# First version of a five-layer leaky-tanh recurrence as a wavefront over layers with hand-placed semaphores, PSUM-resident scaled state, split float32r matmuls and per-engine runtime loops

A Trainium2 kernel in raw Bass, reviewed for correctness before it was run.

## The reference

~~~python
import numpy as np
import jax
import jax.numpy as jnp
def _softmax(x, axis=-1):
    return jax.nn.softmax(x, axis=axis)
def _gelu(x):
    return jax.nn.gelu(x, approximate=True)
def _silu(x):
    return jax.nn.silu(x)
def _sigmoid(x):
    return jax.nn.sigmoid(x)
def _layernorm(x, axis=-1, eps=1e-05):
    m = jnp.mean(x, axis=axis, keepdims=True)
    v = jnp.var(x, axis=axis, keepdims=True)
    return (x - m) / jnp.sqrt(v + eps)
def _scatter_add(tgt, idx, src, axis=0):
    return tgt.at[idx].add(src)
def _segment_sum(src, seg, n):
    return jax.ops.segment_sum(src, seg, n)
kernel_name = 'mk_rec_standalone_d1_rec_r8_05ec71'
def setup_inputs(seed: int=0):
    np.random.seed(seed)
    _w = jnp.asarray
    def _rec_inputs():
        import jax
        import jax.numpy as jnp
        _rk = jax.random.key(seed)
        r_x = -0.000520686 + 1.00062 * jax.random.normal(jax.random.fold_in(_rk, 1), (2048, 256), jnp.float32)
        return r_x
    r_x = _rec_inputs()
    def _L0_rec_setup():
        import jax, jax.numpy as jnp
        import numpy as np
        B, IN, H, OUT, L = (1024, 256, 256, 128, 5)
        ALPHA = 0.5
        key = jax.random.key(seed)
        ks = jax.random.split(key, 8)
        s_in = 1.0 / np.sqrt(IN)
        s_h = 1.0 / np.sqrt(H)
        return {'x': jax.random.normal(ks[0], (B, IN), jnp.float32), 'W_in': jax.random.uniform(ks[1], (H, IN), jnp.float32, -s_in, s_in), 'b_in': jax.random.uniform(ks[2], (H,), jnp.float32, -s_in, s_in), 'Ws': jax.random.normal(ks[3], (L, H, H), jnp.float32) * (0.7 / np.sqrt(H)), 'bs': jax.random.uniform(ks[4], (L, H), jnp.float32, -s_h, s_h), 'scales': jnp.ones((L,), jnp.float32), 'W_head': jax.random.uniform(ks[5], (OUT, H), jnp.float32, -s_h, s_h), 'b_head': jax.random.uniform(ks[6], (OUT,), jnp.float32, -s_h, s_h), 'steps': 30}
    _L0_rec_all = _L0_rec_setup()
    _L0_rec_in = {k: v for k, v in _L0_rec_all.items() if k in ('W_in', 'b_in', 'Ws', 'bs', 'scales', 'W_head', 'b_head')}
    del _L0_rec_all
    return {'r_x': r_x, 'L0_rec_W_in': _L0_rec_in['W_in'], 'L0_rec_b_in': _L0_rec_in['b_in'], 'L0_rec_Ws': _L0_rec_in['Ws'], 'L0_rec_bs': _L0_rec_in['bs'], 'L0_rec_scales': _L0_rec_in['scales'], 'L0_rec_W_head': _L0_rec_in['W_head'], 'L0_rec_b_head': _L0_rec_in['b_head']}
def reference(r_x, L0_rec_W_in, L0_rec_b_in, L0_rec_Ws, L0_rec_bs, L0_rec_scales, L0_rec_W_head, L0_rec_b_head):
    import jax
    import jax.numpy as jnp
    def _L0_rec_ref(x, W_in, b_in, Ws, bs, scales, W_head, b_head, steps):
        import jax, jax.numpy as jnp
        import numpy as np
        B, IN, H, OUT, L = (1024, 256, 256, 128, 5)
        ALPHA = 0.5
        x_emb = x @ W_in.T + b_in
        Wsc = Ws * scales[:, None, None]
        h0 = jnp.zeros((L, x.shape[0], H), x.dtype)
        def step(h, _):
            pre = jnp.concatenate([x_emb[None], h[:-1]], axis=0)
            tgt = jnp.tanh(jnp.einsum('lbi,loi->lbo', pre, Wsc) + bs[:, None, :])
            h_new = (1.0 - ALPHA) * h + ALPHA * tgt
            return (h_new, None)
        h_final, _ = jax.lax.scan(step, h0, None, length=steps)
        return h_final[-1] @ W_head.T + b_head
    y = _L0_rec_ref(r_x, L0_rec_W_in, L0_rec_b_in, L0_rec_Ws, L0_rec_bs, L0_rec_scales, L0_rec_W_head, L0_rec_b_head, 30)
    return y
_drawn_inputs = setup_inputs
def setup_inputs(seed=0):
    import zlib
    import numpy as np
    out = dict(_drawn_inputs(seed))
    spreads = {'L0_rec_scales': (1.0, 0.2)}
    factors = {}
    for name, (base, spread) in spreads.items():
        noise = np.random.default_rng([zlib.crc32(name.encode()), seed]).standard_normal(out[name].shape)
        drawn = base * np.exp(spread * noise) if base else spread * noise
        out[name] = jnp.asarray(drawn.astype(out[name].dtype))
    for name, factor in factors.items():
        out[name] = (out[name] * factor).astype(out[name].dtype)
    return out
~~~

## The kernel

A first version; none has passed the check yet.

The kernel runs 30 steps of a five-layer leaky tanh network on 2048 rows, in four chunks of 512 columns. Layer 0 has a constant target, so its state is a ramp times `t0`, and the input-independent first steps of the other layers are done once on single columns. The pre-activation of each of layers 2 to 4 accumulates in its own pair of PSUM banks: targets are scaled by rising powers of two (`UP`), and the tanh undoes that with `DOWN`. Every large matmul is three float32r passes over high and low parts. The engines walk a diagonal wavefront, with runtime loops for the steady part and unrolled seams that overlap the end of one chunk with the start of the next.

~~~python
from contextlib import ExitStack
import concourse.bass as bass
from concourse import mybir
def leaky_tanh_stack(nc: bass.Bass, x, W_in, b_in, Ws, bs, scales, W_head, b_head, y):
    f32, f32r = mybir.dt.float32, mybir.dt.float32r
    ALU, ACT = mybir.AluOpType, mybir.ActivationFunctionType
    P = 128
    ROWS, IN = x.shape
    L, H, _ = Ws.shape
    OUT = W_head.shape[0]
    STEPS = 30
    HB = H // P
    CH = 512
    NCH = ROWS // CH
    TPC = CH // P
    LAST = L - 1
    WAVES = STEPS - LAST
    SEAM = 4
    assert IN == H and OUT == P and LAST == 4 and WAVES % 2 == 0 and SEAM % 2 == 0
    HALF = 0.5
    UP = [2.0 ** (w - WAVES + 1) for w in range(WAVES)]
    DOWN = [2.0 ** (WAVES - 2 - w) for w in range(WAVES)]
    RAMP = [1.0 - 2.0 ** -(w + 1) for w in range(WAVES)]
    ctx = ExitStack()
    with ctx:
        def sb(name, shape, dt=f32):
            return ctx.enter_context(nc.sbuf_tensor(name, shape, dt))
        def sem(name):
            return ctx.enter_context(nc.semaphore(name))
        ident = sb("ident", [P, P])
        w_rows = sb("w_rows", [P, L + 1, HB, H])
        head_rows = sb("head_rows", [P, H])
        bias_rows = sb("bias_rows", [(L + 1) * HB, P])
        bias = sb("bias", [P, L + 1, HB])
        b_head_all = sb("b_head_all", [P, OUT])
        mat_scale = sb("mat_scale", [P, L + 1])
        w_hi = sb("w_hi", [P, L + 1, HB, H], f32r)
        w_lo = sb("w_lo", [P, L + 1, HB, H], f32r)
        w_full = sb("w_full", [P, L + 1, HB, H])
        head_hi = sb("head_hi", [P, HB, OUT], f32r)
        head_lo = sb("head_lo", [P, HB, OUT], f32r)
        x_rows = sb("x_rows", [P, ROWS // P, IN])
        u_sb = sb("u_sb", [P, NCH, HB * CH])
        up_tab = sb("up_tab", [P, WAVES])
        down_tab = sb("down_tab", [P, WAVES])
        ramp_tab = sb("ramp_tab", [P, WAVES])
        g_col = sb("g_col", [P, LAST, HB])
        z_col = sb("z_col", [P, LAST, HB])
        t_col = sb("t_col", [P, LAST, HB])
        h_col = sb("h_col", [P, LAST, HB])
        tgt = [None] + [sb(f"tgt{l}", [P, 2, HB, CH]) for l in range(1, L)]
        t_hi = [None] + [sb(f"t_hi{l}", [P, 2, HB, CH], f32r) for l in range(1, LAST)]
        t_lo = [None] + [sb(f"t_lo{l}", [P, 2, HB, CH], f32r) for l in range(1, LAST)]
        xT_hi, xT_lo, e_hi, e_lo, t0_hi, t0_lo = t_hi[1], t_lo[1], t_hi[2], t_lo[2], t_hi[3], t_lo[3]
        t0 = tgt[3]
        g4 = sb("g4", [P, HB, CH])
        h4_hi = sb("h4_hi", [P, HB, CH], f32r)
        h4_lo = sb("h4_lo", [P, HB, CH], f32r)
        y_sb = sb("y_sb", [P, TPC, OUT])
        ps = ctx.enter_context(nc.psum_tensor("ps", [P, 8, CH], f32))
        Z_BANK = {2: 2, 3: 4, 4: 6}
        HEAD_BANK, COL_BANK = 0, 1
        XT_BANK, EMB_BANK, T0_BANK, U_BANK = 0, 2, 4, 6
        W_BANK = [2, 4, 6, 3, 5, 7]
        HEADT_BANK, BIAS_BANK = 0, 1
        w_in_sb = [sem(f"w_in_sb{m}") for m in range(L + 1)]
        head_in_sb = sem("head_in_sb")
        bias_in_sb = sem("bias_in_sb")
        scale_in_sb = sem("scale_in_sb")
        b_head_in_sb = sem("b_head_in_sb")
        x_in_sb = [sem(f"x_in_sb{c}") for c in range(NCH)]
        y_stored = sem("y_stored")
        ident_zeroed = sem("ident_zeroed")
        ident_ready = sem("ident_ready")
        const_ready = sem("const_ready")
        tab_step = sem("tab_step")
        bias_T = sem("bias_T")
        bias_ready = sem("bias_ready")
        w_T = sem("w_T")
        w_hi_done = sem("w_hi_done")
        w_full_done = sem("w_full_done")
        w_lo_done = sem("w_lo_done")
        col_mm = sem("col_mm")
        col_z = sem("col_z")
        col_t = sem("col_t")
        col_g = sem("col_g")
        h_col_ready = sem("h_col_ready")
        xT_mm = sem("xT_mm")
        xT_hi_done = sem("xT_hi_done")
        xT_done = sem("xT_done")
        emb_mm = sem("emb_mm")
        e_hi_done = sem("e_hi_done")
        e_done = sem("e_done")
        t0_mm = sem("t0_mm")
        t0_tanh = sem("t0_tanh")
        t0_hi_done = sem("t0_hi_done")
        t0_done = sem("t0_done")
        u_mm = sem("u_mm")
        u_done = sem("u_done")
        tanh_done = [None] + [sem(f"tanh_done{l}") for l in range(1, L)]
        hi_part = [None] + [sem(f"hi_part{l}") for l in range(1, LAST)]
        first_done = sem("first_done")
        split_done = [None] + [sem(f"split_done{l}") for l in range(1, LAST)]
        sum_done = sem("sum_done")
        mm_done = {l: sem(f"mm_done{l}") for l in range(2, L)}
        h4_hi_done = sem("h4_hi_done")
        h4_done = sem("h4_done")
        y_mm = sem("y_mm")
        y_done = sem("y_done")
        def three_passes(out, weights_hi, weights_lo, moving_hi, moving_lo, o):
            return passes(out, weights_hi, weights_lo, moving_hi, moving_lo, o, True)
        def passes(out, weights_hi, weights_lo, moving_hi, moving_lo, o, start):
            cols = slice(o * P, (o + 1) * P)
            ops = []
            for k in range(HB):
                ops += [(weights_hi[:, k, cols], moving_lo[:, k, :]), (weights_hi[:, k, cols], moving_hi[:, k, :]),
                        (weights_lo[:, k, cols], moving_hi[:, k, :])]
            for i, (w, v) in enumerate(ops):
                last = nc.tensor.matmul(out, w, v, start=(start and i == 0), stop=(i == len(ops) - 1),
                                        skip_group_check=True)
            return last
        def wave_number(c, w):
            return c * WAVES + w
        block = ctx.enter_context(nc.Block())
        @block.sync
        def _(sp):
            sp.dma_start(w_rows[:, 0], W_in.rearrange("(b p) i -> p b i", p=P)).then_inc(w_in_sb[0], 16)
            for m in range(1, L + 1, 2):
                sp.dma_start(w_rows[:, m], Ws[m - 1].rearrange("(b p) i -> p b i", p=P)).then_inc(w_in_sb[m], 16)
            sp.dma_start(head_rows[:], W_head).then_inc(head_in_sb, 16)
            for c in range(0, NCH, 2):
                sp.dma_start(x_rows[:, c * TPC:(c + 1) * TPC, :],
                             x[c * CH:(c + 1) * CH, :].rearrange("(n p) i -> p n i", p=P)).then_inc(x_in_sb[c], 16)
            sp.dma_start(b_head_all[:], b_head.rearrange("(a o) -> a o", a=1).broadcast_to([P, OUT])
                         ).then_inc(b_head_in_sb, 16)
            for c in range(NCH):
                sp.wait_ge(y_done, c + 1)
                sp.dma_start(y[c * CH:(c + 1) * CH, :].rearrange("(n p) o -> p n o", p=P),
                             y_sb[:]).then_inc(y_stored, 16)
            sp.wait_ge(y_stored, 16 * NCH)
        @block.gpsimd
        def _(pool):
            nc.gpsimd.memset(ident[:], 0.0).then_inc(ident_zeroed, 1)
            pool.wait_ge(ident_zeroed, 1)
            nc.gpsimd.affine_select(out=ident[:], in_=ident[:], compare_op=ALU.not_equal, fill=1.0, base=0,
                                    pattern=[[-1, P]], channel_multiplier=1).then_inc(ident_ready, 1)
        @block.tensor
        def _(pe):
            pe.wait_ge(ident_ready, 1)
            pe.wait_ge(bias_in_sb, 32)
            NB = (L + 1) * HB
            nc.tensor.transpose(ps[:, BIAS_BANK, 0:NB], bias_rows[:], ident[0:NB, 0:NB]).then_inc(bias_T, 1)
            for m in range(L + 1):
                pe.wait_ge(w_in_sb[m], 16)
                for k in range(HB):
                    for o in range(HB):
                        at = k * H + o * P
                        last = nc.tensor.transpose(ps[:, W_BANK[m], at:at + P],
                                                   w_rows[:, m, o, k * P:(k + 1) * P], ident[:])
                last.then_inc(w_T, 1)
            pe.wait_ge(head_in_sb, 16)
            for k in range(HB):
                last = nc.tensor.transpose(ps[:, HEADT_BANK, k * OUT:(k + 1) * OUT],
                                           head_rows[:, k * P:(k + 1) * P], ident[:])
            last.then_inc(w_T, 1)
            pe.wait_ge(bias_ready, 1)
            pe.wait_ge(w_full_done, LAST - 1)
            for r in range(1, LAST):
                pe.wait_ge(col_t, 1) if r == 1 else pe.wait_ge(col_g, r - 1)
                for l in range(r + 1, LAST + 1):
                    for o in range(HB):
                        at = (l - 1) * HB + o
                        for k in range(HB):
                            last = nc.tensor.matmul(ps[:, COL_BANK, at:at + 1],
                                                    w_full[:, 1 + l, k, o * P:(o + 1) * P],
                                                    g_col[:, l - 2, k:k + 1], start=(k == 0), stop=(k == HB - 1))
                last.then_inc(col_mm, 1)
            def transpose_x(c):
                pe.wait_ge(x_in_sb[c], 16)
                if c == 0:
                    pe.wait_ge(w_lo_done, L + 2)
                    pe.wait_ge(col_z, LAST - 1)
                else:
                    pe.wait_ge(xT_done, c)
                for k in range(HB):
                    for n in range(TPC):
                        last = nc.tensor.transpose(ps[:, XT_BANK + k, n * P:(n + 1) * P],
                                                   x_rows[:, c * TPC + n, k * P:(k + 1) * P], ident[:])
                last.then_inc(xT_mm, 1)
            def product(c, m, bank, ready, free, hi, lo, done):
                pe.wait_ge(ready, c + 1)
                if c == 0:
                    pe.wait_ge(w_hi_done, L + 2)
                    pe.wait_ge(w_lo_done, L + 2)
                else:
                    pe.wait_ge(free, c)
                for o in range(HB):
                    last = three_passes(ps[:, bank + o, :], w_hi[:, m], w_lo[:, m], hi[:, c % 2], lo[:, c % 2], o)
                last.then_inc(done, 1)
            for s in range(NCH + 3):
                if 0 <= s - 3:
                    product(s - 3, 2, U_BANK, t0_done, u_done, t0_hi, t0_lo, u_mm)
                if 0 <= s - 2 < NCH:
                    product(s - 2, 1, T0_BANK, e_done, t0_tanh, e_hi, e_lo, t0_mm)
                if 0 <= s - 1 < NCH:
                    product(s - 1, 0, EMB_BANK, xT_done, e_done, xT_hi, xT_lo, emb_mm)
                if s < NCH:
                    transpose_x(s)
            def layer(l, c, w, first, parity):
                n = wave_number(c, w)
                pe.wait_ge(split_done[l - 1], n + 1)
                for o in range(HB):
                    if not (isinstance(n, int) and n == 0):
                        pe.wait_ge(tanh_done[l], 2 * n + o - 1)
                    elif o == 0:
                        pe.wait_ge(u_done, NCH)
                    passes(ps[:, Z_BANK[l] + o, :], w_hi[:, 1 + l], w_lo[:, 1 + l], t_hi[l - 1][:, parity],
                           t_lo[l - 1][:, parity], o, first).then_inc(mm_done[l], 1)
            def seam(prev, nxt):
                for i in range(SEAM):
                    for l in range(2, L):
                        w = i - (l - 2)
                        if w >= 0 and nxt is not None:
                            layer(l, nxt, w, w == 0, w % 2)
                        elif w < 0 and prev is not None:
                            layer(l, prev, w + WAVES, False, w % 2)
                if prev is not None:
                    pe.wait_ge(h4_done, prev + 1)
                    if not (isinstance(prev, int) and prev == 0):
                        pe.wait_ge(y_done, prev)
                    for n in range(TPC):
                        rows = slice(n * P, (n + 1) * P)
                        ops = []
                        for k in range(HB):
                            ops += [(h4_hi[:, k, rows], head_lo[:, k, :]), (h4_hi[:, k, rows], head_hi[:, k, :]),
                                    (h4_lo[:, k, rows], head_hi[:, k, :])]
                        for j, (a, b) in enumerate(ops):
                            last = nc.tensor.matmul(ps[:, HEAD_BANK, n * OUT:(n + 1) * OUT], a, b,
                                                    start=(j == 0), stop=(j == len(ops) - 1))
                    last.then_inc(y_mm, 1)
            def steady(c):
                with pe.Fori(SEAM, WAVES - 1, 2) as m:
                    for i in range(2):
                        for l in range(2, L):
                            layer(l, c, m + (i - (l - 2)), False, (i - (l - 2)) % 2)
            seam(None, 0)
            with pe.Fori(0, NCH - 1) as c:
                steady(c)
                seam(c, c + 1)
            steady(NCH - 1)
            seam(NCH - 1, None)
        @block.scalar
        def _(act):
            act.dma_start(bias_rows[0:HB, :], b_in.rearrange("(b p) -> b p", p=P)).then_inc(bias_in_sb, 16)
            act.dma_start(bias_rows[HB:(L + 1) * HB, :],
                          bs.rearrange("l (b p) -> (l b) p", p=P)).then_inc(bias_in_sb, 16)
            act.dma_start(mat_scale[:, 1:L + 1], scales.rearrange("(a l) -> a l", a=1).broadcast_to([P, L])
                          ).then_inc(scale_in_sb, 16)
            for m in range(2, L + 1, 2):
                act.dma_start(w_rows[:, m], Ws[m - 1].rearrange("(b p) i -> p b i", p=P)).then_inc(w_in_sb[m], 16)
            for c in range(1, NCH, 2):
                act.dma_start(x_rows[:, c * TPC:(c + 1) * TPC, :],
                              x[c * CH:(c + 1) * CH, :].rearrange("(n p) i -> p n i", p=P)).then_inc(x_in_sb[c], 16)
            act.wait_ge(bias_T, 1)
            nc.scalar.copy(bias[:].rearrange("p m b -> p (m b)"), ps[:, BIAS_BANK, 0:(L + 1) * HB]).then_inc(bias_ready, 1)
            act.wait_ge(bias_ready, 1)
            nc.scalar.activation(g_col[:], bias[:, 2:L + 1, :], ACT.Tanh).then_inc(col_t, 1)
            act.wait_ge(scale_in_sb, 16)
            act.wait_ge(const_ready, 1)
            for m in range(L + 1):
                act.wait_ge(w_T, m + 1)
                nc.scalar.mul(w_hi[:, m].rearrange("p k o -> p (k o)"), ps[:, W_BANK[m], :],
                              mat_scale[:, m:m + 1]).then_inc(w_hi_done, 1)
                if m >= 3:
                    nc.scalar.mul(w_full[:, m].rearrange("p k o -> p (k o)"), ps[:, W_BANK[m], :],
                                  mat_scale[:, m:m + 1]).then_inc(w_full_done, 1)
            act.wait_ge(w_T, L + 2)
            nc.scalar.copy(head_hi[:].rearrange("p k o -> p (k o)"),
                           ps[:, HEADT_BANK, 0:HB * OUT]).then_inc(w_hi_done, 1)
            for r in range(1, LAST):
                act.wait_ge(col_z, r)
                nc.scalar.activation(t_col[:, r:LAST, :], z_col[:, r:LAST, :], ACT.Tanh).then_inc(col_t, 1)
            def embed(c):
                act.wait_ge(emb_mm, c + 1)
                if c >= 2:
                    act.wait_ge(t0_mm, c - 1)
                for o in range(HB):
                    nc.scalar.activation(e_hi[:, c % 2, o, :], ps[:, EMB_BANK + o, :], ACT.Identity,
                                         bias=bias[:, 0, o:o + 1]).then_inc(e_hi_done, 1)
            def target0(c):
                act.wait_ge(t0_mm, c + 1)
                if c >= 2:
                    act.wait_ge(t0_done, c - 1)
                for o in range(HB):
                    last = nc.scalar.activation(t0[:, c % 2, o, :], ps[:, T0_BANK + o, :], ACT.Tanh,
                                                bias=bias[:, 1, o:o + 1])
                last.then_inc(t0_tanh, 1)
            def keep_u(c):
                act.wait_ge(u_mm, c + 1)
                nc.scalar.copy(u_sb[:, c, :], ps[:, U_BANK:U_BANK + HB, :].rearrange("p b n -> p (b n)")
                               ).then_inc(u_done, 1)
            for s in range(NCH + 2):
                if 0 <= s - 2:
                    keep_u(s - 2)
                if 0 <= s - 1 < NCH:
                    target0(s - 1)
                if s < NCH:
                    embed(s)
            address = act.alloc_register("address")
            def taken_after_wait(value, least, most):
                act.reg_mov(address, value)
                return act.snap(address, min_val=least, max_val=most)
            def layer(l, c, w, parity):
                n = wave_number(c, w)
                freed = sum_done if l == LAST else split_done[l]
                for o in range(HB):
                    if l > 1:
                        act.wait_ge(mm_done[l], 2 * n + o + 1)
                    if o == 0 and not (isinstance(n, int) and n < 2):
                        act.wait_ge(freed, n - 1)
                    if l == 1:
                        at = c if isinstance(c, int) else taken_after_wait(c, 0, NCH - 1)
                        source = u_sb[:, bass.ds(at, 1), o * CH:(o + 1) * CH].rearrange("p a n -> p (a n)")
                    else:
                        source = ps[:, Z_BANK[l] + o, :]
                    if isinstance(w, int):
                        scale = RAMP[w] if l == 1 else DOWN[w]
                    else:
                        at = taken_after_wait(w, 1, WAVES - 1)
                        scale = (ramp_tab if l == 1 else down_tab)[:, bass.ds(at, 1)]
                    nc.scalar.activation(tgt[l][:, parity, o, :], source, ACT.Tanh, bias=bias[:, 1 + l, o:o + 1],
                                         scale=scale).then_inc(tanh_done[l], 1)
            def seam(prev, nxt):
                for i in range(SEAM):
                    for l in range(1, L):
                        w = i - (l - 1)
                        c, v = (nxt, w) if w >= 0 else (prev, w + WAVES)
                        if c is not None:
                            layer(l, c, v, v % 2)
            def steady(c):
                with act.Fori(SEAM, WAVES - 1, 2) as m:
                    for i in range(2):
                        for l in range(1, L):
                            layer(l, c, m + (i - (l - 1)), (i - (l - 1)) % 2)
            act.wait_ge(u_done, NCH)
            seam(None, 0)
            act.wait_ge(tab_step, 3)
            with act.Fori(0, NCH - 1) as c:
                steady(c)
                seam(c, c + 1)
            steady(NCH - 1)
            seam(NCH - 1, None)
        @block.vector
        def _(dve):
            nc.vector.memset(mat_scale[:, 0:1], 1.0).then_inc(const_ready, 1)
            for w in range(WAVES):
                last = nc.vector.memset(up_tab[:, w:w + 1], UP[w])
            last.then_inc(tab_step, 1)
            for w in range(WAVES):
                last = nc.vector.memset(down_tab[:, w:w + 1], DOWN[w])
            last.then_inc(tab_step, 1)
            for w in range(WAVES):
                last = nc.vector.memset(ramp_tab[:, w:w + 1], RAMP[w])
            last.then_inc(tab_step, 1)
            dve.wait_ge(const_ready, 1)
            dve.wait_ge(scale_in_sb, 16)
            for m in range(L + 1):
                dve.wait_ge(w_hi_done, m + 1)
                if m >= 3:
                    dve.wait_ge(w_full_done, m - 2)
                nc.vector.scalar_tensor_tensor(
                    out=w_lo[:, m].rearrange("p k o -> p (k o)"), in0=ps[:, W_BANK[m], :], scalar=mat_scale[:, m:m + 1],
                    in1=w_hi[:, m].rearrange("p k o -> p (k o)").bitcast(f32), op0=ALU.mult,
                    op1=ALU.subtract).then_inc(w_lo_done, 1)
            dve.wait_ge(w_hi_done, L + 2)
            nc.vector.tensor_tensor(head_lo[:].rearrange("p k o -> p (k o)"), ps[:, HEADT_BANK, 0:HB * OUT],
                                    head_hi[:].rearrange("p k o -> p (k o)").bitcast(f32),
                                    ALU.subtract).then_inc(w_lo_done, 1)
            dve.wait_ge(bias_ready, 1)
            for r in range(1, LAST):
                dve.wait_ge(col_mm, r)
                nc.vector.scalar_tensor_tensor(
                    out=z_col[:, r:LAST, :].rearrange("p l b -> p (l b)"), in0=ps[:, COL_BANK, r * HB:LAST * HB],
                    scalar=HALF, in1=bias[:, r + 2:L + 1, :].rearrange("p l b -> p (l b)"), op0=ALU.mult,
                    op1=ALU.add).then_inc(col_z, 1)
                dve.wait_ge(col_t, r + 1)
                nc.vector.scalar_tensor_tensor(out=g_col[:, r:LAST, :], in0=g_col[:, r:LAST, :], scalar=HALF,
                                               in1=t_col[:, r:LAST, :], op0=ALU.mult, op1=ALU.add).then_inc(col_g, 1)
            dve.wait_ge(col_g, LAST - 1)
            nc.vector.tensor_scalar(h_col[:], g_col[:], HALF, None, ALU.mult).then_inc(h_col_ready, 1)
            def split_x(c):
                dve.wait_ge(xT_mm, c + 1)
                if c >= 2:
                    dve.wait_ge(emb_mm, c - 1)
                both = ps[:, XT_BANK:XT_BANK + HB, :]
                nc.vector.tensor_copy(xT_hi[:, c % 2], both).then_inc(xT_hi_done, 1)
                dve.wait_ge(xT_hi_done, c + 1)
                nc.vector.tensor_tensor(xT_lo[:, c % 2], both, xT_hi[:, c % 2].bitcast(f32),
                                        ALU.subtract).then_inc(xT_done, 1)
            def split_embedding(c):
                for o in range(HB):
                    dve.wait_ge(e_hi_done, HB * c + o + 1)
                    last = nc.vector.scalar_tensor_tensor(
                        out=e_lo[:, c % 2, o, :], in0=ps[:, EMB_BANK + o, :], scalar=bias[:, 0, o:o + 1],
                        in1=e_hi[:, c % 2, o, :].bitcast(f32), op0=ALU.add, op1=ALU.subtract)
                last.then_inc(e_done, 1)
            def split_t0(c):
                dve.wait_ge(t0_tanh, c + 1)
                if c >= 2:
                    dve.wait_ge(u_mm, c - 1)
                nc.vector.tensor_copy(t0_hi[:, c % 2], t0[:, c % 2]).then_inc(t0_hi_done, 1)
                dve.wait_ge(t0_hi_done, c + 1)
                nc.vector.tensor_tensor(t0_lo[:, c % 2], t0[:, c % 2], t0_hi[:, c % 2].bitcast(f32),
                                        ALU.subtract).then_inc(t0_done, 1)
            for s in range(NCH + 2):
                if 0 <= s - 2:
                    split_t0(s - 2)
                if 0 <= s - 1 < NCH:
                    split_embedding(s - 1)
                if s < NCH:
                    split_x(s)
            dve.wait_ge(h_col_ready, 1)
            dve.wait_ge(tab_step, 3)
            def split(l, c, w, up, first, parity):
                n = wave_number(c, w)
                t = tgt[l][:, parity]
                dve.wait_ge(tanh_done[l], 2 * n + 2)
                if isinstance(n, int) and n < 2:
                    if n == 0 and l == 1:
                        dve.wait_ge(u_mm, NCH)
                else:
                    dve.wait_ge(mm_done[l + 1], 2 * n - 2)
                if first:
                    for o in range(HB):
                        last = nc.vector.tensor_scalar(t[:, o, :], t[:, o, :], h_col[:, l - 1, o:o + 1], None, ALU.add)
                    last.then_inc(first_done, 1)
                    dve.wait_ge(first_done, c * (LAST - 1) + l)
                nc.vector.tensor_scalar(t_hi[l][:, parity], t, up, None, ALU.mult).then_inc(hi_part[l], 1)
                dve.wait_ge(hi_part[l], n + 1)
                nc.vector.scalar_tensor_tensor(out=t_lo[l][:, parity], in0=t, scalar=up,
                                               in1=t_hi[l][:, parity].bitcast(f32), op0=ALU.mult,
                                               op1=ALU.subtract).then_inc(split_done[l], 1)
            def add_target(c, w, up, first, parity):
                n = wave_number(c, w)
                t = tgt[LAST][:, parity]
                dve.wait_ge(tanh_done[LAST], 2 * n + 2)
                if first:
                    if not (isinstance(c, int) and c == 0):
                        dve.wait_ge(h4_done, c)
                    for o in range(HB):
                        last = nc.vector.tensor_scalar(g4[:, o, :], t[:, o, :], h_col[:, LAST - 1, o:o + 1], up,
                                                       ALU.add, ALU.mult)
                    last.then_inc(sum_done, 1)
                else:
                    dve.wait_ge(sum_done, n)
                    nc.vector.scalar_tensor_tensor(out=g4[:], in0=t, scalar=up, in1=g4[:], op0=ALU.mult,
                                                   op1=ALU.add).then_inc(sum_done, 1)
            def seam(prev, nxt):
                for i in range(SEAM):
                    for l in range(1, L):
                        w = i - (l - 1)
                        c, v = (nxt, w) if w >= 0 else (prev, w + WAVES)
                        if l == LAST and i == SEAM - 1 and prev is not None:
                            dve.wait_ge(sum_done, wave_number(prev, WAVES))
                            if not (isinstance(prev, int) and prev == 0):
                                dve.wait_ge(y_mm, prev)
                            nc.vector.tensor_scalar(h4_hi[:], g4[:], HALF, None, ALU.mult).then_inc(h4_hi_done, 1)
                            dve.wait_ge(h4_hi_done, prev + 1)
                            nc.vector.scalar_tensor_tensor(out=h4_lo[:], in0=g4[:], scalar=HALF, in1=h4_hi[:].bitcast(f32),
                                                           op0=ALU.mult, op1=ALU.subtract).then_inc(h4_done, 1)
                        if c is not None:
                            if l == LAST:
                                add_target(c, v, UP[v], v == 0, v % 2)
                            else:
                                split(l, c, v, UP[v], v == 0, v % 2)
            def write_y(c):
                dve.wait_ge(y_mm, c + 1)
                dve.wait_ge(y_stored, 16 * c)
                nc.vector.tensor_tensor(y_sb[:], ps[:, HEAD_BANK, :].rearrange("p (n o) -> p n o", o=OUT),
                                        b_head_all[:].unsqueeze(1).broadcast_to([P, TPC, OUT]),
                                        ALU.add).then_inc(y_done, 1)
            def steady(c):
                with dve.Fori(SEAM, WAVES - 1, 2) as m:
                    for i in range(2):
                        for l in range(1, L):
                            w = m + (i - (l - 1))
                            up = up_tab[:, bass.ds(w, 1)]
                            if l == LAST:
                                add_target(c, w, up, False, (i - (l - 1)) % 2)
                            else:
                                split(l, c, w, up, False, (i - (l - 1)) % 2)
            dve.wait_ge(b_head_in_sb, 16)
            seam(None, 0)
            with dve.Fori(0, NCH - 1) as c:
                steady(c)
                seam(c, c + 1)
                write_y(c)
            steady(NCH - 1)
            seam(NCH - 1, None)
            write_y(NCH - 1)
_INS = ['r_x', 'L0_rec_W_in', 'L0_rec_b_in', 'L0_rec_Ws', 'L0_rec_bs', 'L0_rec_scales', 'L0_rec_W_head', 'L0_rec_b_head']
_OUTS = [((2048, 128), 'float32')]
def kernel(**inputs):
    import numpy as _np
    import concourse.bacc as _bacc
    from concourse import mybir as _mybir
    from concourse.bass_utils import run_bass_kernel_spmd as _run
    nc = _bacc.Bacc("TRN2", target_bir_lowering=False, num_devices=1)
    arrays, args = {}, []
    for name in _INS:
        a = _np.ascontiguousarray(inputs[name])
        arrays[f"in_{name}_dram"] = a
        args.append(nc.dram_tensor(f"in_{name}_dram", a.shape, _mybir.dt.from_np(a.dtype), kind="ExternalInput").ap())
    for i, (shape, dtype) in enumerate(_OUTS):
        dt = _mybir.dt.from_np(_np.dtype(dtype))
        args.append(nc.dram_tensor(f"out_{i}_dram", shape, dt, kind="ExternalOutput").ap())
    leaky_tanh_stack(nc, *args)
    r = _run(nc, [arrays], core_ids=[0])
    return r.results[0]["out_0_dram"]
~~~

## The check

The check is the build for the chip, then a run in the instruction-level simulator with its race detector on. The run must end, and the outputs must be finite and agree with the reference within bounds. The ways it can end:

A. it passes
B. a data race: two accesses to the same memory (SBUF, PSUM or DRAM) that nothing orders, a PSUM bank conflict among them
C. a semaphore race: a wait that different increments can meet, or an increment or clear that is not ordered with a wait and can change what the wait sees
D. deadlock or hang: instructions wait on each other for ever, whether the build finds the cycle, the simulator stops, or the run times out
E. NaN or inf turns up in an output or on the way
F. wrong values: finite, but they differ from the reference by more than the check allows
G. a read of memory that was never written or still holds another tile's data, or an access out of bounds
H. the build refuses the kernel: no space, an operand or instruction that the hardware rules do not allow, or a check of the builder such as low-precision accumulation
I. the chip stops the program with an error

## The review, before the run

**Algebra.** Layer `l` at wave `w` is step `l+1+w`, so layer 4 ends at wave 25, step 30.
- `DOWN[w]*UP[j]` = 2^(j-w-1), the leaky weight. Adding `h_col` to the wave-0 target carries the earlier state.
- `RAMP[w]` = 1-2^-(w+1) matches h0 after w+1 steps. `UP[25]` = 1, so `h4 = HALF*g4`.
- In the column prelude, round `r` updates layers r+1..4 from `g_col[:, l-2]`. `z_col[:, 0]` and `t_col[:, 0]` are never read.

**Space.** SBUF comes to about 179 KiB per partition, PSUM is exactly eight banks, and about 61 semaphores are used.

**Prelude banks.**
- Weights use banks 2, 4, 6, 3, 5, 7, the head 0 and the biases 1.
- ScalarE and VectorE read one weight bank in turn: `w_hi_done, m + 1`, and `w_full_done, m - 2` for m>=3.
- `COL_BANK` reuses the bias bank behind `bias_ready`; each later round waits `col_g, r - 1`.
- `transpose_x(0)` waits `w_lo_done, L + 2` and `col_z, LAST - 1` before taking banks 0 and 1.

**Embedding pipeline.** Two-deep buffers are freed correctly.
- `xT` is freed by `emb_mm, c - 1`, `e_hi` by `t0_mm, c - 1`, `t0` by `t0_done, c - 1`, and `t0_hi` by `u_mm, c - 1`.
- `e_lo` has no wait of its own. VectorE waits on `e_hi_done`, which ScalarE raises only after its own `t0_mm` wait.
- VectorE reads EMB bank `o` only after ScalarE finished that bank.
- Tracing s = 0..6 on the three engines gives no cycle.

**Aliases into the main phase.** `t_hi[1..3]` and `tgt[3]` were xT, e, t0. `dve.wait_ge(u_mm, NCH)` covers the first split, and ScalarE waits `u_done, NCH`. PE waits `u_done, NCH` at n=0 of each layer.

**Main loop counts.**
- PE overwrites bank `o` after `tanh_done >= 2n+o-1`, which is wave n-1, half `o`.
- ScalarE reads it after `mm_done >= 2n+o+1`.
- It rewrites `tgt` after `split_done` or `sum_done >= n-1`, which is wave n-2.
- VectorE rewrites `t_hi/t_lo` after `mm_done[l+1] >= 2n-2`, also wave n-2.
- `first_done` reaches 3c+l because layers 1, 2, 3 have their first wave at i = 0, 1, 2.
- Same-engine reads after writes wait on `hi_part`, `first_done`, `sum_done` or `h4_hi_done`.

**Seams.** On PE, layer 2 covers waves 0–3 then 4–25. Layer 4 covers 0–1 and 2–23, then 24 and 25 in the next seam. ScalarE and VectorE cover theirs likewise. Parities agree because 26 is even. Within an iteration the chain is ScalarE, then VectorE, then PE; ScalarE needs only PE's previous iteration, so there is no cycle.

**Accumulation bits.** Each Z bank holds one (layer, half). Only wave 0's first matmul has `start`, and it covers all 512 columns. By the Trainium skill's page on PSUM, the start clears bits over the bank, which is harmless here. The head's four groups in bank 0 finish one after another.

**Output.** The head waits `h4_done, prev + 1` and `y_done, prev`. `h4_hi` is rewritten after `y_mm, prev`. `y_sb` is rewritten after `y_stored, 16 * c`, with one store in flight.

**Numerics.** High/low splitting drops only the low-low term. The scales are exact powers of two, far from underflow.

**Least trust.** The runtime-valued parts: `Fori(SEAM, WAVES - 1, 2)`, waits on expressions in c and m, and [P,1] operands at register offsets.
- The bound 25 gives m = 4..24, so the largest table index is 25, inside 26 entries. A loop needing an exact multiple of its step would object.
- In layer 1's steady body `address` is rewritten between the `u_sb` offset and the table offset. This is right only because `snap` takes a copy.
- A builder refusal of a register-addressed scalar pointer is the likeliest failure.

Chances: A 0.68, B 0.06, C 0.03, D 0.05, E 0.01, F 0.04, G 0.03, H 0.09, I 0.01.

Forecast: A

## The result

The version passed the check.

## Why

The only evidence shown is one passing run. The reasons below come from the code.

**Z banks.** Banks 2 to 7 hold the running sums of layers 2 to 4 for a whole chunk. For n of 1 or more, PE writes wave n into half `o` only after `pe.wait_ge(tanh_done[l], 2 * n + o - 1)`. Each wave raises `tanh_done` twice, so that count means half `o` of wave n-1 has been read. ScalarE reads after `act.wait_ge(mm_done[l], 2 * n + o + 1)`. The two engines therefore take turns on every bank. With `2 * n + o - 2`, PE could write a bank that ScalarE is still reading: a bank conflict (not run).

**Two-deep SBUF buffers.** ScalarE waits `act.wait_ge(freed, n - 1)`, so wave n-2 has left `tgt`. VectorE waits `dve.wait_ge(mm_done[l + 1], 2 * n - 2)`, so PE has finished with `t_hi` and `t_lo` of wave n-2. Parity alternates across chunks because `WAVES` is 26. An odd count would give one chunk's last wave and the next chunk's wave 0 the same slot, but `WAVES % 2 == 0` is asserted.

**Aliased memory.** `t_hi[1]` to `t_hi[3]`, their low parts and `tgt[3]` first hold the embedding data.
- `dve.wait_ge(u_mm, NCH)` puts all of PE's embedding products before the first split.
- `act.wait_ge(u_done, NCH)` covers `t0`: the last `u_mm` needs the last `t0_done`, which follows VectorE's last read of it.

**Loop trips.** `Fori(SEAM, WAVES - 1, 2)` has m = 4, 6, ..., 24: eleven trips, 22 waves. With four seam diagonals that makes 26 for every layer. A bound of 24 in every engine's loop would leave 24 splits of layer 1 in the first chunk. ScalarE at n = 26 would then wait for `split_done[1]` to reach 25, for ever (not run).

**No cycle at the seam.** PE runs all seam layers before `pe.wait_ge(h4_done, prev + 1)`. VectorE produces `h4` at `i == SEAM - 1`, after layer 3's split there and before layer 4's wave 0 of the new chunk. It calls `write_y(c)` only after the seam, when PE can reach the head without it. Had `write_y(c)` stood before `seam(c, c + 1)`, VectorE would wait on `y_mm` while PE waited for splits not yet made: a deadlock (not run).

**`g4` and `y_sb`.** The new chunk overwrites `g4` only after `dve.wait_ge(h4_done, c)`, so the low part has been taken. `dve.wait_ge(y_stored, 16 * c)` allows one store in flight, so 16 per store cannot be met by a later one.

**Shared reads of a weight bank.** ScalarE reads banks for m >= 3 twice. `dve.wait_ge(w_full_done, m - 2)` keeps VectorE off the bank until the second read ends. Without it the two could read one bank at once (not run).

**Numbers.** `UP[j] * DOWN[w]` is 2^(j-w-1), the leaky weight of target j. The scales are powers of two, and `h_col` added at wave 0 carries the column steps. Only wave 0's first matmul in a bank has `start`, so later waves add. A `start` on every wave would discard earlier targets and give wrong values (not run).

The run settles that the builder accepts table operands at register offsets, waits on loop expressions and a bound that is no whole number of steps away. It does not show the margin of agreement, the run time, or which waits are redundant.

## On a chip

A chip run is not shown, so its timing and the rounding of float32r matmuls and the tanh table stay open. The Trainium skill's page "PSUM — Partial Sum Buffer" says that two engines on one bank and quadrant at once raise an error or give wrong data and that accumulation bits survive from earlier kernels; by the code, the counted waits and each group's first `start` are what guards against both.

## The review in hindsight

The forecast was right. The deciding step was the "Main loop counts" section, which turned the waits that free each buffer into wave numbers, together with the seam paragraph, which counted 26 waves for layers 2 and 4 on PE, took the other engines to be alike and noted that the parities agree. The order "ScalarE, then VectorE, then PE" answered the deadlock question for the waves themselves.

The place it trusted least, register-addressed scalar pointers and loop-valued waits, turned out to be accepted. Its remark that `address` is reused safely only because `snap` takes a copy agrees with the pass.

Two small gaps remain. It checked the tables' index range but not their order: `act.wait_ge(tab_step, 3)` and `dve.wait_ge(tab_step, 3)` put the memsets before the first table read. It also said the seam has no cycle without placing `write_y` and the `h4_done` wait in it, though that is where VectorE and PE wait on each other's output.

## What to carry to other kernels

In a hand-synchronised wavefront, rewrite every wait as "wave k of this buffer has been written, or has been read" and check it at the first, second and last trip and across the seam between chunks. Count the trips of each runtime loop together with its unrolled ends, because the absolute semaphore counts of later chunks depend on that total. Where PSUM holds a running sum that another engine reads midway, check both the turn-taking on the bank and that `start` stands on the first matmul of each sum and on no later one, with no other open sum in that bank and quadrant; the Trainium skill's PSUM page gives bank and quadrant as the unit of conflict.
